# A change to a kernel

A Trainium2 kernel in raw Bass. Each change is traced through the code before it is run; then its result is given, and at the end why.

## The inputs

From the reference program:

~~~python
kernel_name = 'mk_adj_ffn_d1_adj_r2_58db5b'
~~~

The reference program's inputs, by name, type and shape:

~~~text
x: float32 [16, 512, 256]
adj: float32 [16, 512, 512]
L0_gnn_W1: float32 [512, 256]
L0_gnn_b1: float32 [512]
L0_gnn_gamma: float32 [512]
L0_gnn_beta: float32 [512]
L0_gnn_W2: float32 [256, 512]
L0_gnn_b2: float32 [256]
L0_ffn_router_w: float32 [256, 4]
L0_ffn_router_b: float32 [4]
L0_ffn_expert_w: float32 [4, 256, 256]
L0_ffn_expert_b: float32 [4, 256]
L0_ffn_out_w: float32 [256, 256]
L0_ffn_out_b: float32 [256]
L0_ffn_norm_w: float32 [256]
~~~

## The kernel

This version passes the check below. Parts that the changes do not touch are left out, as marked.

~~~python
from contextlib import ExitStack
import concourse.bass as bass
from concourse import mybir
ALU = mybir.AluOpType
ACT = mybir.ActivationFunctionType
F32 = mybir.dt.float32
F16 = mybir.dt.float16
BF16 = mybir.dt.bfloat16
I32 = mybir.dt.int32
X = mybir.AxisListType.X
P = 128
EPS_LN = 1e-5
EPS_RMS = 1e-6
XS = 2.0 ** 11
# ... lines 15 to 18 left out
def build(nc, x, adj, adjt, wrow, w1t, b1, gamma, beta, w2t, b2, rw, rb, ew, eb, ow, ob, nw, out):
    N, C, D = x.shape[0], adj.shape[1], x.shape[3]
    DH = w1t.shape[1]
    NE = ew.shape[1]
    CT, KD, KH = C // P, D // P, DH // P
    CG = 2
    assert (C, D, DH, NE) == (512, 256, 512, 4)
    with ExitStack() as ctx:
        def sb(name, shape, dt):
            return ctx.enter_context(nc.sbuf_tensor(name, shape, dt))
        def sem(name):
            return ctx.enter_context(nc.semaphore(name))
        bank = [ctx.enter_context(nc.psum_tensor(f"bank{i}", [P, 512], F32)) for i in range(8)]
        A1_BANK, D_BANK, A2_BANK, DEG_BANK = (0, 3), 2, (4, 1), 7
        DEG = slice(64, 64 + CT)
        A3_BANK, HNT_BANK, V_BANK, U_BANK, B3_BANK = (0, 3, 4, 1), (2, 0, 2, 0), (1, 2), (3, 4), (1, 2)
        XT_BANK, R_BANK, E_BANK, O_BANK = (5, 6), 7, (5, 6, 7, 5, 6, 7, 5, 6), (6, 7)
        MT_BANK, MB_BANK = 2, (3, 4, 3, 4)
# ... lines 37 to 44 left out
        ewh, ewl = sb("ewh", [P, KD, NE * D], F16), sb("ewl", [P, KD, NE * D], F16)
        owh, owl = sb("owh", [P, KD, D], F16), sb("owl", [P, KD, D], F16)
        rwh, rwl = sb("rwh", [P, KD, NE], F16), sb("rwl", [P, KD, NE], F16)
        gam, bet = sb("gam", [P, KH], F32), sb("bet", [P, KH], F32)
        b1b = sb("b1b", [P, DH], F32)
        nwb = sb("nwb", [P, D], F32)
        rbb = sb("rbb", [P, CT, NE], F32)
        ebcol = sb("ebcol", [P, NE * D // P], F32)
# ... lines 53 to 67 left out
        ksc = sb("ksc", [P, 8], F32)
        ident = sb("ident", [P, P], F32)
        ident16 = sb("ident16", [P, P], F16)
        one16 = sb("one16", [P, 1], F16)
        epsln, epsrms = sb("epsln", [P, CT], F32), sb("epsrms", [P, CT], F32)
        mhalf, mone = sb("mhalf", [P, CT], F32), sb("mone", [P, CT], F32)
        tri = sb("tri", [P, CT, NE, NE], F32)
        sel = sb("sel", [P, NE, P], F16)
# ... lines 76 to 78 left out
        xin = sb("xin", [P, CT, D], F32)
# ... lines 80 to 87 left out
        xn = sb("xn", [P, CT, D], F32)
        xsh, xsl = sb("xsh", [P, CT, D], F16), sb("xsl", [P, CT, D], F16)
        xb = sb("xb", [P, CT, D], F32)
# ... lines 91 to 103 left out
        x1 = sb("x1", [P, CT, D], F32)
# ... lines 105 to 107 left out
        x2 = sb("x2", [P, CT, D], F32)
        x2o = sb("x2o", [P, CT, D], F32)
        xth, xtl = sb("xth", [P, KD, C], F16), sb("xtl", [P, KD, C], F16)
        spare, spare_p = sb("spare", [P, 1], F32), sb("spare_p", [P, 1], F32)
        lg = sb("lg", [P, CT, NE], F32)
        ldf, tie, beat = (sb(n, [P, CT, NE, NE], F32) for n in ("ldf", "tie", "beat"))
        rank, lsel, arg, th, wt, mask = (sb(n, [P, CT, NE], F32) for n in ("rank", "lsel", "arg", "th", "wt", "mask"))
        lsum = sb("lsum", [P, CT], F32)
        silu = sb("silu", [P, 4, 512], F32)
        m16 = sb("m16", [P, CT, P], F16)
        mt16 = sb("mt16", [P, C], F16)
        comb = sb("comb", [P, KD, C], F32)
        cth, ctl = sb("cth", [P, KD, C], F16), sb("ctl", [P, KD, C], F16)
        y = sb("y", [P, CT, D], F32)
        ysq = sb("ysq", [P, D], F32)
        yms, yme, yrr = (sb(n, [P, CT], F32) for n in ("yms", "yme", "yrr"))
        yf = sb("yf", [P, CT, D], F32)
# ... lines 125 to 128 left out
        table_set, a_abs, b_abs, c_abs, a_hi, b_hi, c_hi = (
            sem(n) for n in ("table_set", "a_abs", "b_abs", "c_abs", "a_hi", "b_hi", "c_hi"))
        own, a_mag, b_mag, c_mag = (sem(n) for n in ("own", "a_mag", "b_mag", "c_mag"))
        a_scale, b_scale, c_scale = (sem(n) for n in ("a_scale", "b_scale", "c_scale"))
        a_lo, b_lo, c_lo, vb_dn = (sem(n) for n in ("a_lo", "b_lo", "c_lo", "vb_dn"))
        bw_rdy = sem("bw_rdy")
        x_in, adj_in, adjt_in, x1_st, out_st = sem("x_in"), sem("adj_in"), sem("adjt_in"), sem("x1_st"), sem("out_st")
        deg_rdy, a3_rdy, hnt_rdy = sem("deg_rdy"), sem("a3_rdy"), sem("hnt_rdy")
        a1_rdy, a2_rdy, v_rdy, u_rdy, b3_rdy = (sem(n) for n in ("a1_rdy", "a2_rdy", "v_rdy", "u_rdy", "b3_rdy"))
        xt_rdy, o_rdy = sem("xt_rdy"), sem("o_rdy")
        d_rdy, lg_rdy, mt_rdy = sem("d_rdy"), sem("lg_rdy"), sem("mt_rdy")
        mb_rdy = sem("mb_rdy")
        e_rdy = sem("e_rdy")
        a1_hi, relu_dn, hn_dn, hnt_hi, u_hi, x2_dn, sq_dn, xn_dn = (
            sem(n) for n in ("a1_hi", "relu_dn", "hn_dn", "hnt_hi", "u_hi", "x2_dn", "sq_dn", "xn_dn"))
        a2_hi, v_hi, xt_hi, ct_hi = (sem(n) for n in ("a2_hi", "v_hi", "xt_hi", "ct_hi"))
        xs_hi, th_dn, mt_cp = sem("xs_hi"), sem("th_dn"), sem("mt_cp")
        silu_dn = sem("silu_dn")
        h_made, ht_made, xs_lo, xstat, lg_dn, arg_dn, mask_dn = (
            sem(n) for n in ("h_made", "ht_made", "xs_lo", "xstat", "lg_dn", "arg_dn", "mask_dn"))
        d_step = sem("d_step")
        r_step = sem("r_step")
        a1_lo, z_dn, hbn_dn, hstat, hnt_lo, u_lo, x1_dn, ybn_dn, xbn_dn, yf_dn = (
            sem(n) for n in ("a1_lo", "z_dn", "hbn_dn", "hstat", "hnt_lo", "u_lo", "x1_dn", "ybn_dn", "xbn_dn", "yf_dn"))
# ... lines 153 to 172 stand in the diff
            sp.dma_start(wf[:, :, :], wrow).then_inc(wrow_in, 16)
            sp.dma_start(xin[:, :, :], x[0]).then_inc(x_in, 16)
            for dst, src in ((bet[:, :], beta), (gam[:, :], gamma),
                             (w2f[:, :, :], w2t.rearrange("(k p) f -> p k f", p=P))):
                sp.dma_start(dst, src).then_inc(b_in, 16)
            sp.dma_start(adjin[:, :, :], adj[0].rearrange("(t p) e -> p t e", p=P)).then_inc(adj_in, 16)
            for dst, src in ((w1f[:, :, :], w1t.rearrange("(k p) h -> p k h", p=P)),
                             (b1b[:, :], b1.to_broadcast([P, DH]))):
                sp.dma_start(dst, src).then_inc(a_in, 16)
            sp.dma_start(adjtin[:, :, :], adjt[0].rearrange("(t p) c -> p t c", p=P)).then_inc(adjt_in, 16)
            for dst, src in (
                (ewf[:, :, :].rearrange("p k (e h) -> p k e h", e=NE), ew.rearrange("(k p) e h -> p k e h", p=P)),
                (owf[:, :, :], ow.rearrange("(k p) h -> p k h", p=P)),
                (rwf[:, :, :], rw.rearrange("(k p) e -> p k e", p=P)),
                (ebcol[:, :], eb),
                (nwb[:, :], nw.to_broadcast([P, D])), (rbb[:, 0, :], rb.to_broadcast([P, NE])),
            ):
                sp.dma_start(dst, src).then_inc(c_in, 16)
            def body(sp, g, conv, ffn, late, prep):
                if prep:
                    sp.wait_ge(xn_dn, 4 * g + 4)
                    sp.dma_start(xin[:, :, :], x[g + 1]).then_inc(x_in, 16)
                    sp.wait_ge(h_made, g + 1)
                    sp.dma_start(adjin[:, :, :], adj[g + 1].rearrange("(t p) e -> p t e", p=P)).then_inc(adj_in, 16)
                    sp.wait_ge(ht_made, g + 1)
                    sp.dma_start(adjtin[:, :, :], adjt[g + 1].rearrange("(t p) c -> p t c", p=P)).then_inc(adjt_in, 16)
                if ffn:
                    f = g - 1
                    sp.wait_ge(x1_dn, 4 * f + 4)
                    sp.dma_start(out[f], x1[:, :, :]).then_inc(x1_st, 16)
                if conv:
                    sp.wait_ge(xn_dn, 4 * g + 4)
                    sp.dma_start(xb[:, :, :], xn[:, :, :]).then_inc(xn_kept, 16)
                if conv and not ffn:
                    sp.wait_ge(vb_dn, 1)
                    for part in range(3):
                        sp.dma_start(vbias[32 * part:32 * part + 1, :], vbparts[:, part, :]).then_inc(vb_row, 16)
                if ffn:
# ... lines 211 to 218 stand in the diff
            nc.gpsimd.memset(epsln[:, :], EPS_LN).then_inc(tables, 1)
            nc.gpsimd.memset(mhalf[:, :], -0.5).then_inc(tables, 1)
            nc.gpsimd.memset(mone[:, :], -1.0).then_inc(tables, 1)
            nc.gpsimd.memset(ident16[:, :], 0.0).then_inc(tables, 1)
            nc.gpsimd.memset(ident[:, :], 0.0).then_inc(tables, 1)
            nc.gpsimd.memset(tri[:, :, :, :], 1.0).then_inc(tables, 1)
            nc.gpsimd.memset(epsrms[:, :], EPS_RMS).then_inc(tables, 1)
            nc.gpsimd.memset(mags[:, :], 0.0).then_inc(tables, 1)
            nc.gpsimd.memset(ones4[:, :], 1.0).then_inc(tables, 1)
            nc.gpsimd.memset(ones[:, :], 1.0).then_inc(tables, 1)
            nc.gpsimd.memset(sel[:, :, :], 0.0).then_inc(tables, 1)
            nc.gpsimd.memset(vbias[:, :], 0.0).then_inc(tables, 1)
            nc.gpsimd.memset(m16[:, :, :], 0.0).then_inc(tables, 1)
            nc.gpsimd.memset(one16[:, :], 1.0).then_inc(tables, 1)
            gp.wait_ge(tables, 14)
            for m in (ident16, ident):
                gp.affine_select(out=m[:, :], in_=m[:, :], compare_op=ALU.not_equal, fill=1.0, base=0,
                                 pattern=[[-1, P]], channel_multiplier=1).then_inc(tables, 1)
            gp.affine_select(out=tri[:, :, :, :], in_=tri[:, :, :, :], compare_op=ALU.is_gt, fill=0.0, base=0,
                             pattern=[[0, CT], [1, NE], [-1, NE]], channel_multiplier=0).then_inc(tables, 1)
            for i, part in enumerate((0, NE)):
                gp.wait_ge(tables, 17 + i)
                gp.affine_select(out=sel[:, :, :], in_=sel[:, :, :], compare_op=ALU.not_equal, fill=1.0, base=-part,
# ... lines 242 to 250 left out
            ALL = slice(0, CT)
            def split_w():
# ... lines 253 to 258 left out
                gp.wait_ge(wp_dn, 3)
                tt(wr2[:, :, :], wr1[:, :, :], wparts[:, :, :, 1], ALU.subtract).then_inc(wp_dn, 1)
                gp.wait_ge(wp_dn, 4)
                nc.gpsimd.tensor_copy(wparts[:, :, :, 2], wr2[:, :, :]).then_inc(wp_dn, 1)
                gp.wait_ge(wp_dn, 5)
            def prep_x(g, again=True):
                if again:
                    gp.wait_ge(d_rdy, g)
                root(xstat, xmv, xve, xrs, xnm, xnb, xrs_st, g, 4, 0, ALL, 1, 1)
                if not again:
                    split_w()
                nc.gpsimd.tensor_copy(wcur[:, :, :], wparts[:, g, :, :]).then_inc(w_cur, 1)
            def add_x(g):
                gp.wait_ge(xn_kept, 16 * g + 16)
                gp.dma_start(xb[:, :, :], x[g], accum_op=ALU.add).then_inc(xb_x, 16)
            def add_b2(g):
                gp.wait_ge(xb_x, 16 * g + 16)
                tt(spare_p[:, :], mone[:, 0:1], mone[:, 0:1], ALU.mult)
                gp.dma_start(xb[:, :, :], b2, accum_op=ALU.add).then_inc(xb_dn, 16)
            def add_x2(f):
                gp.wait_ge(x2_dn, 4 * f + 4)
# ... lines 280 to 296 stand in the diff
                    add_x2(f)
                if conv and ffn:
                    add_x(g)
                if conv:
                    for t in range(CT):
                        root(hstat, hmv, hve, hrs, hnm, hnb, hrs_st, g, 16, 4 * t, slice(t, t + 1), 4, t + 1)
                    if not ffn:
# ... lines 304 to 320 stand in the diff
            def prep_x(g, tiles, again=True):
                if tiles[0] == 0:
                    act.wait_ge(xrs_st, 4 * g + 4)
                    if again:
                        act.wait_ge(xn_kept, 16 * g)
                        act.wait_ge(xs_lo, g)
                for t in tiles:
                    af(xn[:, t, :], xin[:, t, :], ACT.Identity, bias=xnb[:, t:t + 1],
                       scale=xrs[:, t:t + 1]).then_inc(xn_dn, 1)
            def prep_x_hi(g, again=True):
                act.wait_ge(xn_dn, 4 * g + 4)
                if again:
                    act.wait_ge(a1_rdy, 2 * g)
                af(xsh[:, :, :], xn[:, :, :], ACT.Copy, scale=XS).then_inc(xs_hi, 1)
            act.wait_ge(tables, 1)
            af(ysq[:, 0:1], epsln[:, 0:1], ACT.Silu).then_inc(table_set, 1)
            def flat3(t):
                return t[:, :, :].rearrange("p k n -> p (k n)")
            def setup_abs_a():
                act.wait_ge(a_in, 32)
                af(absbuf[:, 0, :], flat3(w1f), ACT.Abs).then_inc(a_abs, 1)
# ... lines 342 to 363 left out
            def expert(act, f, i):
# ... lines 365 to 367 left out
                af(silu[:, i % 4, :], bank[E_BANK[i]][:, :], ACT.Silu, bias=ebcol[:, i:i + 1],
                   scale=ksc[:, 2:3]).then_inc(silu_dn, 1)
# ... lines 370 to 375 left out
            def norm_h(act, g, t):
                act.wait_ge(hrs_st, 16 * g + 4 * t + 4)
                af(hn[:, t, :], r[:, t, :], ACT.Identity, bias=hnb[:, t:t + 1],
                   scale=hrs[:, t:t + 1]).then_inc(hn_dn, 1)
# ... lines 380 to 390 left out
            def squares(act, f, j):
                act.wait_ge(y_dn, 2 * f + j + 1)
                for t in range(CG * j, CG * j + CG):
                    if t > 0:
                        act.wait_ge(sq_dn, 4 * f + t)
                    af(ysq[:, :], y[:, t, :], ACT.Square, scale=D ** -0.5, accum_out=yms[:, t:t + 1]).then_inc(sq_dn, 1)
# ... lines 397 to 402 left out
            def x2_part(act, f, j):
                act.wait_ge(yrs_st, 8 * f + 4 * j + 4)
                for t in range(CG * j, CG * j + CG):
                    af(x2[:, t, :], x1[:, t, :], ACT.Identity, bias=ynb[:, t:t + 1],
                       scale=yrs[:, t:t + 1]).then_inc(x2_dn, 1)
            def body(act, g, conv, ffn, late, prep):
# ... lines 409 to 494 left out
                if conv:
                    v_part(act, g, 1)
                if conv:
                    for e in range(CT):
                        if e % CG == 0:
                            act.wait_ge(u_rdy, 2 * g + e // CG + 1)
                        af(uh[:, e, :], bank[U_BANK[e // CG]][:, D * (e % CG):D * (e % CG) + D], ACT.Copy,
                           scale=be[:, e:e + 1]).then_inc(u_hi, 1)
                if conv and not ffn:
# ... lines 504 to 513 stand in the diff
            TT, TS, STT = v.tensor_tensor, v.tensor_scalar, v.scalar_tensor_tensor
            count = [0]
            def done(ins):
                count[0] += 1
# ... lines 518 to 524 stand in the diff
                    dve.wait_ge(u_rdy, 2 * g)
                TS(h16[:, :, :], adjin[:, :, :], 0.0, None, ALU.not_equal).then_inc(h_made, 1)
            def prep_ht(g):
                dve.wait_ge(adjt_in, 16 * g + 16)
                TS(ht16[:, :, :], adjtin[:, :, :], 0.0, None, ALU.not_equal).then_inc(ht_made, 1)
            def prep_x_stats(g):
                dve.wait_ge(x_in, 16 * g + 16)
                for t in range(CT):
                    v.bn_stats(xbn[:, t, :], xin[:, t, :]).then_inc(xbn_dn, 1)
            def prep_x_aggr(g, again=True):
# ... lines 535 to 538 left out
                for t in range(CT):
                    ins = v.bn_aggr(xmv[:, t, :], xbn[:, t, :])
                ins.then_inc(xstat, 1)
            def prep_x_lo(g):
                dve.wait_ge(xs_hi, g + 1)
                STT(xsl[:, :, :], xn[:, :, :], XS, xsh[:, :, :], ALU.mult, ALU.subtract).then_inc(xs_lo, 1)
# ... lines 545 to 586 left out
            def setup_bias(src, n, col, scale, parts, s_dn):
                done(TS(bval[:, 0:n], src[:, :], wsc[:, col:col + 1], scale, ALU.mult, ALU.mult))
                for part in range(3):
                    ins = v.tensor_copy(parts[:, part, :], bval[:, 0:n])
# ... lines 591 to 655 left out
            def y_part(f, j):
                dve.wait_ge(o_rdy, 2 * f + j + 1)
                if j == 0:
                    dve.wait_ge(x2o_dn, 16 * f + 16)
                s = slice(CG * j, CG * j + CG)
                STT(y[:, s, :], bank[O_BANK[j]][:, :].rearrange("p (t d) -> p t d", t=CG), ksc[:, 3:4], x2o[:, s, :],
                    ALU.mult, ALU.add).then_inc(y_dn, 1)
            def a1_part(g, j):
                dve.wait_ge(a1_hi, 4 * g + CG * j + CG)
                for e in range(CG * j, CG * j + CG):
                    STT(a1l[:, e, :], bank[A1_BANK[j]][:, D * (e % CG):D * (e % CG) + D], be[:, e:e + 1], a1h[:, e, :],
                        ALU.mult, ALU.subtract).then_inc(a1_lo, 1)
            def d_vector(g):
                dve.wait_ge(d_rdy, g + 1)
                v.reduce_sum(dsum[:, :], bank[D_BANK][:, 0:CT * 4].rearrange("p (t w) -> p t w", w=4)[:, :, 0:3],
                             X).then_inc(d_step, 1)
                dve.wait_ge(d_step, 6 * g + 1)
                TS(dclip[:, :], dsum[:, :], 1.2e-38, None, ALU.max).then_inc(d_step, 1)
                dve.wait_ge(d_step, 6 * g + 2)
                v.reciprocal(drec[:, :], dclip[:, :]).then_inc(d_step, 1)
                dve.wait_ge(d_step, 6 * g + 3)
                STT(dn[:, :], dsum[:, :], 0.0, drec[:, :], ALU.is_gt, ALU.mult).then_inc(d_step, 1)
                dve.wait_ge(d_step, 6 * g + 4)
                TS(dna[:, :], dn[:, :], ksc[:, 0:1], None, ALU.mult).then_inc(d_step, 1)
            def route(f):
                dve.wait_ge(lg_rdy, f + 1)
                STT(lg[:, :, :], bank[R_BANK][:, 0:CT * NE].rearrange("p (t e) -> p t e", e=NE), ksc[:, 4:5],
                    rbb[:, :, :], ALU.mult, ALU.add).then_inc(lg_dn, 1)
                dve.wait_ge(lg_dn, f + 1)
# ... lines 685 to 693 stand in the diff
                STT(lsel[:, :, :], rank[:, :, :], 1.5, lg[:, :, :], ALU.is_lt, ALU.mult).then_inc(r_step, 1)
                dve.wait_ge(r_step, 9 * f + 5)
                v.reduce_sum(lsum[:, :], lsel[:, :, :], X).then_inc(r_step, 1)
                dve.wait_ge(r_step, 9 * f + 6)
                STT(arg[:, :, :], lsum[:, :].unsqueeze(2).to_broadcast([P, CT, NE]), -0.5, lg[:, :, :],
                    ALU.mult, ALU.add).then_inc(arg_dn, 1)
            def make_mask(f):
                dve.wait_ge(th_dn, f + 1)
                TS(wt[:, :, :], th[:, :, :], 0.5, 0.5, ALU.mult, ALU.add).then_inc(r_step, 1)
                dve.wait_ge(r_step, 9 * f + 7)
                STT(mask[:, :, :], rank[:, :, :], 1.5, wt[:, :, :], ALU.is_lt, ALU.mult).then_inc(r_step, 1)
                dve.wait_ge(r_step, 9 * f + 8)
                v.tensor_copy(m16[:, :, 0:NE], mask[:, :, :]).then_inc(r_step, 1)
                dve.wait_ge(r_step, 9 * f + 9)
                TT(m16[:, :, NE:2 * NE], mask[:, :, :], m16[:, :, 0:NE], ALU.subtract).then_inc(mask_dn, 1)
            def finish(q, tiles, last, again):
                if again and tiles[0] == 0:
                    dve.wait_ge(out_st, 32 * q)
                for t in tiles:
                    dve.wait_ge(rr_st, 2 * q + (4 if last and t >= CG else 2))
                    STT(yf[:, t, :], y[:, t, :], yrr[:, t:t + 1], nwb[:, :], ALU.mult, ALU.mult).then_inc(yf_dn, 1)
            def x1_half(g, j, again):
                if j == 0:
                    dve.wait_ge(xb_dn, 16 * g + 16)
                    dve.wait_ge(d_step, 6 * g + 6)
                    if again:
                        dve.wait_ge(x1_st, 16 * g)
                dve.wait_ge(b3_rdy, 2 * g + j + 1)
                for t in range(CG * j, CG * j + CG):
                    STT(x1[:, t, :], bank[B3_BANK[j]][:, D * (t % CG):D * (t % CG) + D],
                        dnb[:, t:t + 1], xb[:, t, :], ALU.mult, ALU.add).then_inc(x1_dn, 1)
            def stats_x1(g, j):
                for t in range(CG * j, CG * j + CG):
                    dve.wait_ge(x1_dn, 4 * g + t + 1)
                    v.bn_stats(ybn[:, t, :], x1[:, t, :]).then_inc(ybn_dn, 1)
                dve.wait_ge(ybn_dn, 4 * g + CG * j + CG)
                v.memset(spare[:, :], 0.0)
                for t in range(CG * j, CG * j + CG):
                    ins = v.bn_aggr(ymv[:, t, :], ybn[:, t, :])
                ins.then_inc(ystat, 1)
# ... lines 734 to 738 left out
            def body(dve, g, conv, ffn, late, prep):
# ... lines 740 to 851 left out
                if conv:
                    hnt_part(g, 3)
                    if not ffn:
                        largest(c_turn, slice(EX, RW + 1), 2, c_top)
                    v_part(g, 0)
                    if not ffn:
                        prep_x_stats(g + 1)
                        prep_x_aggr(g + 1)
                if ffn:
                    ct_part(f, 0)
                    ct_part(f, 1)
                if conv:
                    v_part(g, 1)
                    if not ffn:
# ... lines 866 to 872 stand in the diff
                        if e % CG == 0:
# ... lines 874 to 886 stand in the diff
            def three(outp, lh, ll, rh, rl, first, last):
                mm(outp, lh, rh, start=first, stop=False)
                mm(outp, lh, rl, start=False, stop=False)
                return mm(outp, ll, rh, start=False, stop=last)
            def beta_w2():
                pe.wait_ge(b_in, 48)
                for m in range(D // P):
                    for k in range(KH):
                        ins = mm(bank[6][:, m:m + 1], w2f[:, k, :].rearrange("p (n m) -> p m n", m=D // P)[:, m, :], bet[:, k:k + 1],
                                 start=(k == 0), stop=(k == KH - 1))
                ins.then_inc(bw_rdy, 1)
            def turn_mags(s_mag, cols, i, s_turn):
                pe.wait_ge(s_mag, 1)
                nc.tensor.transpose(bank[5][0:cols.stop - cols.start, P * i:P * i + P], mags[:, cols],
                                    ident[:, :]).then_inc(s_turn, 1)
            def spread_max(s_top, n, i, s_max):
                pe.wait_ge(s_top, 1)
                mm(bank[5][:, 384 + 8 * i:384 + 8 * i + n], ones4[0:n, :], topd[0:n, i, 0:n],
                   start=True, stop=True).then_inc(s_max, 1)
            def expert_half(f, i):
                if i == 2:
                    pe.wait_ge(lg_dn, f + 1)
                if i >= 3:
                    pe.wait_ge(silu_dn, 8 * f + i - 2)
                for k in range(KD):
                    ins = three(bank[E_BANK[i]][:, :], ewh[:, k, P * i:P * i + P], ewl[:, k, P * i:P * i + P],
                                xth[:, k, :], xtl[:, k, :], k == 0, k == KD - 1)
                ins.then_inc(e_rdy, 1)
            def transposed_mask(f):
                pe.wait_ge(mask_dn, f + 1)
                for t in range(CT):
                    ins = nc.tensor.transpose(bank[MT_BANK][:, 0:256].bitcast(F16)[:, P * t:P * t + P],
# ... lines 919 to 928 left out
            def transposed_h(g, t):
# ... lines 930 to 932 left out
                for k in range(KH):
                    ins = nc.tensor.transpose(bank[HNT_BANK[t]][:, P * k:P * k + P], hn[:, t, P * k:P * k + P], ident[:, :])
                ins.then_inc(hnt_rdy, 1)
            def v_tile(g, t):
# ... lines 937 to 941 left out
                for k in range(KH):
                    ins = three(b, hnth[:, t, P * k:P * k + P], hntl[:, t, P * k:P * k + P], w2h[:, k, :], w2l[:, k, :],
# ... lines 944 to 946 left out
            def out_product(f, j):
                pe.wait_ge(ct_lo, 2 * f + j + 1)
                for t in range(CG * j, CG * j + CG):
                    b = bank[O_BANK[j]][:, D * (t % CG):D * (t % CG) + D]
                    for k in range(KD):
                        ins = three(b, cth[:, k, P * t:P * t + P], ctl[:, k, P * t:P * t + P], owh[:, k, :], owl[:, k, :],
                                    k == 0, k == KD - 1)
                ins.then_inc(o_rdy, 1)
            def incidence(g, banks, weights, hi, lo, s_lo, per, s_rdy):
                def part(e, ks):
                    b = bank[banks[e // CG]][:, D * (e % CG):D * (e % CG) + D]
                    for k in ks:
                        mm(b, weights[:, k, P * e:P * e + P], hi[:, k, :], start=(k == 0), stop=False)
                        ins = mm(b, weights[:, k, P * e:P * e + P], lo[:, k, :], start=False, stop=(k == CT - 1))
                    return ins
# ... lines 962 to 982 left out
            def body(pe, g, conv, ffn, late, prep):
                f = g - 1
                if conv:
# ... lines 986 to 1013 left out
                    for t in range(CT):
                        for k in range(CT):
                            ins = mm(bank[D_BANK][:, 4 * t:4 * t + 3], ht16[:, k, P * t:P * t + P], wcur[:, k, :],
# ... lines 1017 to 1023 left out
                if ffn:
                    for j in range(2):
                        pe.wait_ge(x2_dn, 4 * f + CG * j + CG)
                        for k in range(KD):
                            for t in range(CG):
                                ins = nc.tensor.transpose(bank[XT_BANK[j]][:, 256 * k + P * t:256 * k + P * t + P],
# ... lines 1030 to 1035 left out
                if ffn:
# ... lines 1037 to 1039 left out
                    for t in range(CT):
                        for k in range(KD):
                            ins = three(bank[R_BANK][:, NE * t:NE * t + NE], xth[:, k, P * t:P * t + P],
# ... lines 1043 to 1048 left out
                if conv:
                    if not ffn:
                        pe.wait_ge(a_lo, 1)
                    for t in range(CT):
                        for k in range(KD):
                            if t == 0:
                                pe.wait_ge(a2_lo, 2 * g + k + 1)
                            ins = three(bank[A3_BANK[t]][:, :], a2h[:, k, P * t:P * t + P], a2l[:, k, P * t:P * t + P],
# ... lines 1057 to 1079 left out
                    pe.wait_ge(vb_row, 48)
                if conv:
                    v_tile(g, 0)
                    transposed_h(g, 2)
                    v_tile(g, 1)
                    transposed_h(g, 3)
                    v_tile(g, 2)
                if conv:
                    if not ffn:
                        turn_mags(c_mag, slice(EX, RW + 1), 2, c_turn)
# ... lines 1090 to 1105 stand in the diff
    import concourse.bacc as bacc
    from concourse.bass_utils import run_bass_kernel_spmd
    def arr(a):
        return np.ascontiguousarray(a)
    def by_partition(a):
        return arr(a.reshape(n, c // P, P, d).transpose(0, 2, 1, 3))
    def repeated(a):
        return arr(np.broadcast_to(np.asarray(a).reshape(1, 1, d), (P, c // P, d)))
    x, adj = np.asarray(x), np.asarray(adj)
    n, c, d = x.shape
# ... lines 1116 to 1142 left out
~~~

## The check

Each version is built for the chip and then run in the instruction-level simulator with its race detector on. The run must end, and the outputs must be finite and agree with the reference within bounds. A version can fail by a data race, a semaphore race, a deadlock, NaN or inf, wrong values, a read of memory that it has not written, or a refusal by the build. The simulator fills memory that was never written with NaN and refuses most reads of bytes that still belong to an earlier tile.

## Change 1, to the kernel above

~~~diff
--- before.py
+++ after.py
@@ -153,20 +153,25 @@
         ystat, be_max, be_dn = sem("ystat"), sem("be_max"), sem("be_dn")
         a2_lo, v_lo, xt_lo, ct_lo, y_dn = (sem(n) for n in ("a2_lo", "v_lo", "xt_lo", "ct_lo", "y_dn"))
         comb_st = sem("comb_st")
+        last_ob, last_sum, last_w, last_dn, last_st = (
+            sem(n) for n in ("last_ob", "last_sum", "last_w", "last_dn", "last_st"))
         xrs_st, yrs_st = sem("xrs_st"), sem("yrs_st")
         hrs_st = sem("hrs_st")
         rr_st = sem("rr_st")
         xn_kept, xb_x, xb_dn = sem("xn_kept"), sem("xb_x"), sem("xb_dn")
         w_cur, x2o_set, x2o_dn = sem("w_cur"), sem("x2o_set"), sem("x2o_dn")
-        def steps(eng, body):
+        LAST = N - 1
+        def silu_e(e):
+            return silu[:, 2 * (e % 2):2 * (e % 2) + 2, :]
+        T_E, T_XT, T_R, T_MB, T_O, T_ROW = (1, 2, 5), (5, 0), (3, 4), ((6, 7), (0, 3)), (6, 7), CG * P
+        def steps(eng, body, tail):
             body(eng, 0, conv=True, ffn=False, late=False, prep=True)
             body(eng, 1, conv=True, ffn=True, late=False, prep=True)
             body(eng, 2, conv=True, ffn=True, late=True, prep=True)
             with eng.Fori(3, N - 1) as g:
                 body(eng, g, conv=True, ffn=True, late=True, prep=True)
             body(eng, N - 1, conv=True, ffn=True, late=True, prep=False)
-            body(eng, N, conv=False, ffn=True, late=True, prep=False)
-            body(eng, N + 1, conv=False, ffn=False, late=True, prep=False)
+            tail(eng)
         block = ctx.enter_context(nc.Block())
         @block.sync
         def _(sp):
@@ -211,8 +216,17 @@
                     if late:
                         sp.wait_ge(y_dn, 2 * f)
                     sp.dma_start(x2o[:, :, :], ob).then_inc(x2o_set, 16)
-            steps(sp, body)
-            sp.wait_ge(out_st, 32 * N)
+            def tail(sp):
+                sp.wait_ge(xn_dn, 4 * N)
+                sp.dma_start(xin[:, :, :], ob).then_inc(last_ob, 16)
+                sp.wait_ge(last_dn, CG)
+                sp.dma_start(out[LAST][:, 0:CG, :], xn[:, 0:CG, :]).then_inc(last_st, 16)
+                for t in range(CG, CT):
+                    sp.wait_ge(last_dn, t + 1)
+                    sp.dma_start(out[LAST][:, t:t + 1, :], xn[:, t:t + 1, :]).then_inc(last_st, 16)
+            steps(sp, body, tail)
+            sp.wait_ge(out_st, 32 * LAST)
+            sp.wait_ge(last_st, 16 * (1 + CG))
         @block.gpsimd
         def _(gp):
             tt = nc.gpsimd.tensor_tensor
@@ -280,17 +294,23 @@
                 gp.wait_ge(x2o_set, 16 * f + 16)
                 tt(spare_p[:, :], mone[:, 0:1], mone[:, 0:1], ALU.mult)
                 gp.dma_start(x2o[:, :, :], x2[:, :, :], accum_op=ALU.add).then_inc(x2o_dn, 16)
+            def roots_y(f, s, k):
+                gp.wait_ge(sq_dn, 4 * f + s.stop)
+                tt(yme[:, s], yms[:, s], epsrms[:, s], ALU.add).then_inc(rr_st, 1)
+                gp.wait_ge(rr_st, 2 * f + k + 1)
+                tt(yrr[:, s], yme[:, s], mhalf[:, s], ALU.pow).then_inc(rr_st, 1)
+            def add_yf(q, j):
+                s = slice(CG * j, CG * j + CG)
+                gp.wait_ge(yf_dn, 4 * q + CG * j + CG)
+                if j == 0:
+                    gp.wait_ge(x1_st, 16 * q + 16)
+                gp.dma_start(out[q][:, s, :], yf[:, s, :], accum_op=ALU.add).then_inc(out_st, 16)
             prep_x(0, again=False)
             def body(gp, g, conv, ffn, late, prep):
                 f, q = g - 1, g - 2
                 if late:
                     for j in range(2):
-                        s = slice(CG * j, CG * j + CG)
-                        gp.wait_ge(yf_dn, 4 * q + CG * j + CG)
-                        if j == 0:
-                            gp.wait_ge(x1_st, 16 * q + 16)
-                        gp.dma_start(out[q][:, s, :], yf[:, s, :],
-                                     accum_op=ALU.add).then_inc(out_st, 16)
+                        add_yf(q, j)
                 if prep and ffn:
                     prep_x(g + 1)
                 if ffn:
@@ -304,17 +324,28 @@
                         add_x(g)
                         prep_x(g + 1)
                     add_b2(g)
-                if ffn:
-                    for j in range(1 if conv else 2):
-                        s = ALL if conv else slice(CG * j, CG * j + CG)
-                        gp.wait_ge(sq_dn, 4 * f + s.stop)
-                        tt(yme[:, s], yms[:, s], epsrms[:, s], ALU.add).then_inc(rr_st, 1)
-                        gp.wait_ge(rr_st, 2 * f + 2 * j + 1)
-                        tt(yrr[:, s], yme[:, s], mhalf[:, s], ALU.pow).then_inc(rr_st, 1)
+                if ffn and prep:
+                    roots_y(f, ALL, 0)
                 if conv:
                     for j in range(2):
                         root(ystat, ymv, yve, yrs, ynm, ynb, yrs_st, g, 8, 4 * j, slice(CG * j, CG * j + CG), 2, j + 1)
-            steps(gp, body)
+            def tail(gp):
+                gp.wait_ge(x2_dn, 4 * LAST + 4)
+                gp.wait_ge(last_ob, 16)
+                tt(spare_p[:, :], mone[:, 0:1], mone[:, 0:1], ALU.mult)
+                gp.dma_start(xin[:, :, :], x2[:, :, :], accum_op=ALU.add).then_inc(x2o_dn, 16)
+                roots_y(LAST - 1, ALL, 0)
+                for j in range(2):
+                    add_yf(LAST - 1, j)
+                s = slice(0, T_ROW)
+                for e in range(1, NE):
+                    gp.wait_ge(comb_st, 7 * LAST + e + 1)
+                    if e > 1:
+                        gp.wait_ge(last_sum, e - 1)
+                    tt(comb[:, :, s], comb[:, :, s], silu_e(e)[:, :, s], ALU.add).then_inc(last_sum, 1)
+                for j in range(2):
+                    roots_y(LAST, slice(CG * j, CG * j + CG), 2 * j)
+            steps(gp, body, tail)
         @block.scalar
         def _(act):
             af = nc.scalar.activation
@@ -504,10 +535,65 @@
                     prep_x(g + 1, range(CT))
                     prep_x_hi(g + 1)
                     setup_hi(c_scale, ((rwf, rwh, RW), (owf, owh, OW)), c_hi)
-                if ffn:
+                if ffn and prep:
                     squares(act, f, 0)
                     squares(act, f, 1)
-            steps(act, body)
+            def last_experts(act, h, e):
+                c = slice(T_ROW * h, T_ROW * h + T_ROW)
+                act.wait_ge(e_rdy, 8 * LAST + 4 * h + e + 1)
+                if e >= 2:
+                    if h == 0:
+                        act.wait_ge(comb_st, 7 * LAST + 1)
+                        if e == 3:
+                            act.wait_ge(last_sum, 1)
+                    else:
+                        act.wait_ge(comb_st, 7 * LAST + 4 + (1 if e == 2 else 3))
+                for m in range(2):
+                    i = 2 * e + m
+                    b = bank[T_E[(4 * h + e) % 3]][:, T_ROW * m:T_ROW * m + T_ROW]
+                    af(silu[:, i % 4, c], b, ACT.Silu, bias=ebcol[:, i:i + 1], scale=ksc[:, 2:3]).then_inc(silu_dn, 1)
+            def last_xt(act, h):
+                act.wait_ge(xt_rdy, 2 * LAST + h + 1)
+                af(xth[:, :, T_ROW * h:T_ROW * h + T_ROW],
+                   bank[T_XT[h]][:, :].rearrange("p (k c) -> p k c", k=KD), ACT.Copy, scale=XS).then_inc(xt_hi, 1)
+            def last_tanh(act, h):
+                s = slice(CG * h, CG * h + CG)
+                act.wait_ge(arg_dn, LAST + h + 1)
+                af(th[:, s, :], arg[:, s, :], ACT.Tanh).then_inc(th_dn, 1)
+            def last_mask(act, h):
+                act.wait_ge(mt_rdy, LAST + h + 1)
+                af(mt16[:, T_ROW * h:T_ROW * h + T_ROW], bank[T_R[h]][:, 0:P].bitcast(F16), ACT.Copy).then_inc(mt_cp, 1)
+            def last_ct(act, h):
+                if h == 0:
+                    act.wait_ge(last_sum, 3)
+                else:
+                    act.wait_ge(comb_st, 7 * LAST + 11)
+                c = slice(T_ROW * h, T_ROW * h + T_ROW)
+                af(cth[:, :, c], comb[:, :, c], ACT.Copy, scale=ksc[:, 5:6]).then_inc(ct_hi, 1)
+            def tail(act):
+                x2_part(act, LAST, 0)
+                last_xt(act, 0)
+                x2_part(act, LAST, 1)
+                last_xt(act, 1)
+                squares(act, LAST - 1, 0)
+                squares(act, LAST - 1, 1)
+                last_experts(act, 0, 0)
+                last_tanh(act, 0)
+                last_experts(act, 0, 1)
+                last_tanh(act, 1)
+                last_mask(act, 0)
+                last_experts(act, 0, 2)
+                last_experts(act, 0, 3)
+                last_mask(act, 1)
+                last_experts(act, 1, 0)
+                last_experts(act, 1, 1)
+                last_ct(act, 0)
+                last_experts(act, 1, 2)
+                last_experts(act, 1, 3)
+                last_ct(act, 1)
+                squares(act, LAST, 0)
+                squares(act, LAST, 1)
+            steps(act, body, tail)
         @block.vector
         def _(dve):
             v = nc.vector
@@ -518,7 +604,7 @@
                 ins.then_inc(own, 1)
                 dve.wait_ge(own, count[0])
             def flat(t):
-                return t[:, :, :, :].rearrange("p t e j -> p (t e j)")
+                return t.rearrange("p t e j -> p (t e j)")
             def prep_h(g, again=True):
                 dve.wait_ge(adj_in, 16 * g + 16)
                 if again:
@@ -685,9 +771,9 @@
                 TT(ldf[:, :, :, :], lg[:, :, :].unsqueeze(2).to_broadcast([P, CT, NE, NE]),
                    lg[:, :, :].unsqueeze(3).to_broadcast([P, CT, NE, NE]), ALU.subtract).then_inc(r_step, 1)
                 dve.wait_ge(r_step, 9 * f + 1)
-                STT(flat(tie), flat(ldf), 0.0, flat(tri), ALU.is_ge, ALU.mult).then_inc(r_step, 1)
+                STT(flat(tie[:, :, :, :]), flat(ldf[:, :, :, :]), 0.0, flat(tri[:, :, :, :]), ALU.is_ge, ALU.mult).then_inc(r_step, 1)
                 dve.wait_ge(r_step, 9 * f + 2)
-                STT(flat(beat), flat(ldf), 0.0, flat(tie), ALU.is_gt, ALU.max).then_inc(r_step, 1)
+                STT(flat(beat[:, :, :, :]), flat(ldf[:, :, :, :]), 0.0, flat(tie[:, :, :, :]), ALU.is_gt, ALU.max).then_inc(r_step, 1)
                 dve.wait_ge(r_step, 9 * f + 3)
                 v.reduce_sum(rank[:, :, :], beat[:, :, :, :], X).then_inc(r_step, 1)
                 dve.wait_ge(r_step, 9 * f + 4)
@@ -866,7 +952,7 @@
                         setup_scale_c()
                 if prep and ffn:
                     prep_x_lo(g + 1)
-                if ffn:
+                if ffn and prep:
                     y_part(f, 0)
                 if conv:
                     for e in range(CT):
@@ -874,13 +960,111 @@
                             dve.wait_ge(u_hi, 4 * g + e + CG)
                         STT(ul[:, e, :], bank[U_BANK[e // CG]][:, D * (e % CG):D * (e % CG) + D],
                             be[:, e:e + 1], uh[:, e, :], ALU.mult, ALU.subtract).then_inc(u_lo, 1)
-                if ffn:
+                if ffn and prep:
                     y_part(f, 1)
                 if prep:
                     prep_h(g + 1)
                     if not ffn:
                         prep_x_lo(g + 1)
-            steps(dve, body)
+            def last_route(h):
+                s = slice(CG * h, CG * h + CG)
+                step = 9 * LAST + 6 * h
+                dve.wait_ge(lg_rdy, LAST + h + 1)
+                STT(lg[:, s, :], bank[T_R[h]][:, 0:CG * NE].rearrange("p (t e) -> p t e", e=NE), ksc[:, 4:5],
+                    rbb[:, s, :], ALU.mult, ALU.add).then_inc(lg_dn, 1)
+                dve.wait_ge(lg_dn, LAST + h + 1)
+                TT(ldf[:, s, :, :], lg[:, s, :].unsqueeze(2).to_broadcast([P, CG, NE, NE]),
+                   lg[:, s, :].unsqueeze(3).to_broadcast([P, CG, NE, NE]), ALU.subtract).then_inc(r_step, 1)
+                dve.wait_ge(r_step, step + 1)
+                STT(flat(tie[:, s, :, :]), flat(ldf[:, s, :, :]), 0.0, flat(tri[:, s, :, :]), ALU.is_ge, ALU.mult).then_inc(r_step, 1)
+                dve.wait_ge(r_step, step + 2)
+                STT(flat(beat[:, s, :, :]), flat(ldf[:, s, :, :]), 0.0, flat(tie[:, s, :, :]), ALU.is_gt, ALU.max).then_inc(r_step, 1)
+                dve.wait_ge(r_step, step + 3)
+                v.reduce_sum(rank[:, s, :], beat[:, s, :, :], X).then_inc(r_step, 1)
+                dve.wait_ge(r_step, step + 4)
+                STT(lsel[:, s, :], rank[:, s, :], 1.5, lg[:, s, :], ALU.is_lt, ALU.mult).then_inc(r_step, 1)
+                dve.wait_ge(r_step, step + 5)
+                v.reduce_sum(lsum[:, s], lsel[:, s, :], X).then_inc(r_step, 1)
+                dve.wait_ge(r_step, step + 6)
+                STT(arg[:, s, :], lsum[:, s].unsqueeze(2).to_broadcast([P, CG, NE]), -0.5, lg[:, s, :],
+                    ALU.mult, ALU.add).then_inc(arg_dn, 1)
+            def last_mask(h):
+                s = slice(CG * h, CG * h + CG)
+                step = 9 * LAST + 6 + 3 * h
+                dve.wait_ge(th_dn, LAST + h + 1)
+                TS(wt[:, s, :], th[:, s, :], 0.5, 0.5, ALU.mult, ALU.add).then_inc(r_step, 1)
+                dve.wait_ge(r_step, step + 7)
+                STT(mask[:, s, :], rank[:, s, :], 1.5, wt[:, s, :], ALU.is_lt, ALU.mult).then_inc(r_step, 1)
+                dve.wait_ge(r_step, step + 8)
+                v.tensor_copy(m16[:, s, 0:NE], mask[:, s, :]).then_inc(r_step, 1)
+                dve.wait_ge(r_step, step + 9)
+                TT(m16[:, s, NE:2 * NE], mask[:, s, :], m16[:, s, 0:NE], ALU.subtract).then_inc(mask_dn, 1)
+            def last_xt(h):
+                c = slice(T_ROW * h, T_ROW * h + T_ROW)
+                dve.wait_ge(xt_hi, 2 * LAST + h + 1)
+                STT(xtl[:, :, c], bank[T_XT[h]][:, :].rearrange("p (k c) -> p k c", k=KD), XS, xth[:, :, c],
+                    ALU.mult, ALU.subtract).then_inc(xt_lo, 1)
+            def last_weigh(h, e):
+                c = slice(T_ROW * h, T_ROW * h + T_ROW)
+                m = bank[T_MB[h][e // 2]][:, T_ROW * (e % 2):T_ROW * (e % 2) + T_ROW]
+                dve.wait_ge(mb_rdy, 4 * LAST + 4 * h + e + 1)
+                dve.wait_ge(silu_dn, 8 * LAST + 8 * h + 2 * e + 2)
+                dst = comb if e == 0 else silu_e(e)
+                TT(dst[:, :, c], silu_e(e)[:, :, c], m.unsqueeze(1).to_broadcast([P, KD, T_ROW]),
+                   ALU.mult).then_inc(comb_st, 1)
+            def last_add(e):
+                c = slice(T_ROW, 2 * T_ROW)
+                dve.wait_ge(comb_st, 7 * LAST + 4 + 2 * e)
+                TT(comb[:, :, c], comb[:, :, c], silu_e(e)[:, :, c], ALU.add).then_inc(comb_st, 1)
+            def last_ct(h):
+                c = slice(T_ROW * h, T_ROW * h + T_ROW)
+                dve.wait_ge(ct_hi, 2 * LAST + h + 1)
+                STT(ctl[:, :, c], comb[:, :, c], ksc[:, 5:6], cth[:, :, c], ALU.mult, ALU.subtract).then_inc(ct_lo, 1)
+            def last_y(h):
+                s = slice(CG * h, CG * h + CG)
+                dve.wait_ge(o_rdy, 2 * LAST + h + 1)
+                if h == 0:
+                    dve.wait_ge(x2o_dn, 16 * LAST + 16)
+                STT(y[:, s, :], bank[T_O[h]][:, :].rearrange("p (t d) -> p t d", t=CG), ksc[:, 3:4], xin[:, s, :],
+                    ALU.mult, ALU.add).then_inc(y_dn, 1)
+                dve.wait_ge(y_dn, 2 * LAST + h + 1)
+                TT(xb[:, s, :], y[:, s, :], nwb[:, :].unsqueeze(1).to_broadcast([P, CG, D]), ALU.mult).then_inc(last_w, 1)
+            def last_out(h):
+                dve.wait_ge(last_w, h + 1)
+                dve.wait_ge(rr_st, 2 * LAST + 2 * h + 2)
+                for t in range(CG * h, CG * h + CG):
+                    STT(xn[:, t, :], xb[:, t, :], yrr[:, t:t + 1], x1[:, t, :], ALU.mult, ALU.add).then_inc(last_dn, 1)
+            def tail(dve):
+                x1_half(LAST, 0, True)
+                stats_x1(LAST, 0)
+                x1_half(LAST, 1, True)
+                stats_x1(LAST, 1)
+                y_part(LAST - 1, 0)
+                y_part(LAST - 1, 1)
+                last_xt(0)
+                last_xt(1)
+                last_route(0)
+                last_route(1)
+                last_mask(0)
+                last_mask(1)
+                finish(LAST - 1, (0, 1), False, True)
+                finish(LAST - 1, (2, 3), False, False)
+                for e in range(NE):
+                    last_weigh(0, e)
+                last_weigh(1, 0)
+                last_weigh(1, 1)
+                last_add(1)
+                last_ct(0)
+                last_weigh(1, 2)
+                last_add(2)
+                last_weigh(1, 3)
+                last_add(3)
+                last_y(0)
+                last_ct(1)
+                last_out(0)
+                last_y(1)
+                last_out(1)
+            steps(dve, body, tail)
         @block.tensor
         def _(pe):
             mm = nc.tensor.matmul
@@ -1090,16 +1274,96 @@
                     v_tile(g, 3)
                     if not ffn:
                         spread_max(c_top, 4, 2, c_max)
-                if ffn:
+                if ffn and prep:
                     out_product(f, 0)
                 if conv:
                     incidence(g, U_BANK, h16, vh, vl, v_lo, 2, u_rdy)
-                if ffn:
+                if ffn and prep:
                     out_product(f, 1)
                 if conv:
                     incidence(g, B3_BANK, ht16, uh, ul, u_lo, 4, b3_rdy)
+            def last_turn(h):
+                pe.wait_ge(x2_dn, 4 * LAST + CG * h + CG)
+                for k in range(KD):
+                    for t in range(CG):
+                        ins = nc.tensor.transpose(bank[T_XT[h]][:, 256 * k + P * t:256 * k + P * t + P],
+                                                  x2[:, CG * h + t, P * k:P * k + P], ident[:, :])
+                ins.then_inc(xt_rdy, 1)
+            def last_router(h):
+                pe.wait_ge(xt_lo, 2 * LAST + h + 1)
+                for t in range(CG):
+                    for k in range(KD):
+                        c = slice(T_ROW * h + P * t, T_ROW * h + P * t + P)
+                        ins = three(bank[T_R[h]][:, NE * t:NE * t + NE], xth[:, k, c], xtl[:, k, c], rwh[:, k, :],
+                                    rwl[:, k, :], k == 0, k == KD - 1)
+                ins.then_inc(lg_rdy, 1)
+            def last_experts(h, e):
+                u = 4 * h + e
+                c = slice(T_ROW * h, T_ROW * h + T_ROW)
+                if u < 3:
+                    pe.wait_ge(x1_dn, 4 * N)
+                else:
+                    pe.wait_ge(silu_dn, 8 * LAST + 2 * (u - 3) + 2)
+                for m in range(2):
+                    i = 2 * e + m
+                    b = bank[T_E[u % 3]][:, T_ROW * m:T_ROW * m + T_ROW]
+                    for k in range(KD):
+                        ins = three(b, ewh[:, k, P * i:P * i + P], ewl[:, k, P * i:P * i + P], xth[:, k, c], xtl[:, k, c],
+                                    k == 0, k == KD - 1)
+                ins.then_inc(e_rdy, 1)
+            def last_turn_mask(h):
+                pe.wait_ge(mask_dn, LAST + h + 1)
+                for t in range(CG):
+                    ins = nc.tensor.transpose(bank[T_R[h]][:, 0:P].bitcast(F16)[:, P * t:P * t + P],
+                                              m16[:, CG * h + t, :], ident16[:, :])
+                ins.then_inc(mt_rdy, 1)
+            def last_rows(h):
+                pe.wait_ge(mt_cp, LAST + h + 1)
+                if h == 0:
+                    pe.wait_ge(y_dn, 2 * LAST)
+                for e in range(NE):
+                    mm(bank[T_MB[h][e // 2]][:, T_ROW * (e % 2):T_ROW * (e % 2) + T_ROW], sel[:, e, :],
+                       mt16[:, T_ROW * h:T_ROW * h + T_ROW], start=True, stop=True).then_inc(mb_rdy, 1)
+            def last_out(h):
+                def part(first):
+                    for t in range(CG):
+                        b = bank[T_O[h]][:, D * t:D * t + D]
+                        c = slice(T_ROW * h + P * t, T_ROW * h + P * t + P)
+                        for k in range(KD):
+                            if first:
+                                mm(b, cth[:, k, c], owh[:, k, :], start=(k == 0), stop=False)
+                                mm(b, cth[:, k, c], owl[:, k, :], start=False, stop=False)
+                            else:
+                                ins = mm(b, ctl[:, k, c], owh[:, k, :], start=False, stop=(k == KD - 1))
+                    if not first:
+                        ins.then_inc(o_rdy, 1)
+                pe.wait_ge(ct_hi, 2 * LAST + h + 1)
+                part(True)
+                pe.wait_ge(ct_lo, 2 * LAST + h + 1)
+                part(False)
+            def tail(pe):
+                out_product(LAST - 1, 0)
+                out_product(LAST - 1, 1)
+                last_turn(0)
+                last_turn(1)
+                last_router(0)
+                last_experts(0, 0)
+                last_experts(0, 1)
+                last_router(1)
+                last_experts(0, 2)
+                last_turn_mask(0)
+                last_experts(0, 3)
+                last_rows(0)
+                last_turn_mask(1)
+                last_experts(1, 0)
+                last_rows(1)
+                last_experts(1, 1)
+                last_experts(1, 2)
+                last_experts(1, 3)
+                last_out(0)
+                last_out(1)
             pe.wait_ge(tables, 19)
-            steps(pe, body)
+            steps(pe, body, tail)
 def kernel(x, adj, L0_gnn_W1, L0_gnn_b1, L0_gnn_gamma, L0_gnn_beta, L0_gnn_W2, L0_gnn_b2, L0_ffn_router_w,
            L0_ffn_router_b, L0_ffn_expert_w, L0_ffn_expert_b, L0_ffn_out_w, L0_ffn_out_b, L0_ffn_norm_w):
     import numpy as np
~~~

### Trace

1. The hunks in order.
 - Semaphores: `last_ob`, `last_sum`, `last_w`, `last_dn`, `last_st` are added. `T_E`, `T_XT`, `T_R`, `T_MB`, `T_O` name PSUM banks. The two drain bodies become `tail`.
 - SP: `xin` is loaded with `ob`; `xn` is stored to `out[LAST]`.
 - Pool: an accumulate of `x2` into `xin`, `roots_y`, `add_yf`, and three `comb` adds over columns 0:256.
 - ACT: per-half experts, tanh, mask copy, `cth`, squares.
 - DVE: `flat` takes an AP; per-half routing, weighing, adds, y and output.
 - PE: per-half transposes, router, experts, mask rows and `last_out`.
 - The `ffn` blocks gain `and prep`, moving some work of f = N-2 from body N-1 into the tail.

2. Do the moved blocks keep their counts? Body N-1 has `prep=False`, so squares, `roots_y`, `y_part` and `out_product` for LAST-1 are skipped there and occur once each in the tails. In `roots_y(LAST-1, ALL, 0)` the wait `2 * f + k + 1` is met by its first increment. `finish(LAST-1, ...)` waits `out_st` at 32(LAST-1). Body N-1 adds q = N-3, which is the last of LAST-1 pairs. These counts meet.

3. Does `r_step` fit its constants? `last_route(0)` makes six increments, from 9L to 9L+6. `last_route(1)` starts from step 9L+6 and ends at 9L+12. `last_mask(0)` has step 9L+6; its first operation gives 9L+13, which is `step + 7`. It ends at 9L+15. `last_mask(1)` has step 9L+9, and its first operation gives 9L+16. Exact.

4. Does `comb_st` protect the `silu` slots? The four `last_weigh(0, e)` give 7L+1 to 7L+4. Then `last_weigh(1,0)` gives 5, `last_weigh(1,1)` 6, `last_add(1)` 7, weigh 8, add 9, weigh 10, add 11 (each over 7L). The add waits are 4+2e = 6, 8, 10. ACT expert (0,2) overwrites slots 0 and 1 after 7L+1, the read of e=0. Expert (0,3) overwrites slots 2 and 3 after `last_sum` 1, Pool's add of e=1. Expert (1,2) waits for 5, (1,3) for 7, and `last_ct(1)` for 11. Pool's columns 0:256 and the DVE's 256:512 are disjoint. No overwrite is early.

5. Can the queues wait in a ring? PE `last_turn_mask(0)` needs DVE `last_mask(0)`, which follows `last_route(1)`, which needs `last_router(1)`; that is earlier on PE. `last_tanh(0)` and `last_tanh(1)` come behind experts 0 and 1 only. ACT expert (0,2) needs `last_weigh(0,0)`, hence `last_rows(0)`, which on PE follows experts (0,3). That is u=3, needing only `silu_dn` 8L+2. DVE `finish` before `last_weigh` needs `rr_st`, from squares placed early on ACT. DVE `last_y(0)` precedes `last_ct(1)`, and needs PE `last_out(0)`, which needs only `last_ct(0)` and PE experts (1,3); u=7 waits for 8L+10. No ring.

6. Are reused banks free? Bank 5 goes from `T_XT[0]` to u=2; `last_router(0)` had already waited on `xt_lo`. Banks 1 and 2 wait on `x1_dn` 4N. Banks 6 and 7 for the rows wait on `y_dn` 2L. For `last_rows(1)`, bank 0 is freed by `xt_lo` in `last_router(1)`, and bank 3 by the first `mt_cp`. Banks 6 and 7 for `last_out` follow `ct_hi`, which follows `last_sum` 3 and thus the last h=0 weigh. Ordered.

7. SBUF reuse. `xin` takes `ob` after all `xn_dn`, whose chain includes the statistics reads. Pool accumulates after `last_ob`, and DVE reads after `x2o_dn` 16L+16. `xb` is overwritten on DVE after its readers signalled `x1_dn`, which `stats_x1` waited on. `xn` is overwritten after `xb_dn`, which implies that the copy out of it landed. Every new read finds written bytes.

8. Accumulation flags in the small groups. In `last_experts` each `m` half finishes both k before the next half starts. `last_router` likewise finishes t=0 before t=1. `last_rows` uses single matmuls with start and stop, which clear bits but leave the other half's data intact. All three are sound.

9. Is `last_out` sound in the same way? `part(True)` runs over t inside one bank: `b = bank[T_O[h]][:, D * t:D * t + D]`. For h=0, bank 6:
 - t=0, columns 0:256: k=0 starts, then `owl`, then k=1 twice. This group is left open (`stop=False`).
 - t=1, columns 256:512: `start=(k == 0)` is true again, in the same bank and over all 128 partitions.
 
 The Trainium skill's PSUM page states that a first matmul clears the written bits of the whole 2 KiB bank on the quadrants it writes, leaving the data, and that a later matmul without the flag overwrites where the bit is clear. So t=1's start clears the bits of columns 0:256, while t=0's partial sum still sits there.

10. Followed onward: `part(False)` for t=0, k=0 issues `mm(b, ctl[:, k, c], owh[:, k, :], start=False, ...)`. The bits of 0:256 are clear, so this product overwrites the high sum; k=1 then adds to it. Columns 0:256 end as ctl·owh alone. For t=1 no start follows its own, so columns 256:512 are complete. The `ct_lo` wait between the parts orders this and does not restore bits. The original `out_product` ran `three` to completion per t, so no group was open at the next start. For h=1, bank 7 repeats the loss.

11. Effect: `last_y` reads the bank and adds `xin`. Token tiles 0 and 2 of the last graph get only the rounding residue of the expert product. Their `y`, root mean square and `out[LAST]` rows are finite but lack essentially the whole output projection.

12. Weighing: waits, banks and slots traced in steps 2 to 7 show no earlier failure. The bit clear in `last_out` is certain on every schedule, since PE writes land in issue order. The forecast is finite, wrong values in half of the last graph's tiles.

Verdict before the run: it gives wrong values (chance of passing: 5 in 100).

### Result

The version failed with a data race.

~~~text
PsumBankConflict: PSUM bank conflict (core 0): DVE READ(bank6) and the earlier PE WRITE(bank6) both use PSUM bank 6, partitions 0-31, and nothing orders them: the earlier instruction is PE instruction #5554 and engine DVE is only synchronized with PE instructions through #5553.
Prior Instruction I-4474 :  PE Matmult out=[dt.float32@bank6_set+256:[[512, 128], [1, 256]]] in=[dt.float16@mt16_set:[[512, 128], [1, 256]], dt.float16@sel_set+128:[[512, 128], [1, 128]]] start_tensor_calc=True stop_tensor_calc=True tile_size=(128, 128) tile_position=(0, 0)  update:S[mb_rdy]++1
Current Instruction I-2411 : DVE TensorTensor wait:S[silu_dn]>=122 out=[dt.float32@comb_set:[[1024, 128], [512, 2], [1, 256]]] in=[dt.float32@silu_set:[[2048, 128], [512, 2], [1, 256]], dt.float32@bank6_set:[[512, 128], [0, 2], [1, 256]]] op=AluOpType.mult  update:S[comb_st]++1
~~~

## Trying a fix

DVE `last_weigh(0, 0)` reads bank 6, columns 0:256, with nothing ordering it against PE #5554, the `sel_set+128` product of e=1 into `bank6_set+256`. `last_rows` increments `mb_rdy` per row, two rows share a bank, and `mb_rdy` at 4 * LAST + 4 * h + e + 1 counts only through row e, here #5553. Disjoint columns do not separate engines in one bank and quadrant. The same slip stands at e=2 and in h=1, banks 7 and 0; on bank 3 only the `mb_rdy` count is short. The wait must count both rows of the bank; one line covers all four. Separately, steps 9 and 10 hold: `last_out` starts t=1 while t=0 is open, clearing its written bits, in banks 6 and 7. Each tile's group must close before the next starts.

~~~diff
--- before.py
+++ after.py
@@ -1008,5 +1008,5 @@
                 c = slice(T_ROW * h, T_ROW * h + T_ROW)
                 m = bank[T_MB[h][e // 2]][:, T_ROW * (e % 2):T_ROW * (e % 2) + T_ROW]
-                dve.wait_ge(mb_rdy, 4 * LAST + 4 * h + e + 1)
+                dve.wait_ge(mb_rdy, 4 * LAST + 4 * h + 2 * (e // 2) + 2)
                 dve.wait_ge(silu_dn, 8 * LAST + 8 * h + 2 * e + 2)
                 dst = comb if e == 0 else silu_e(e)
@@ -1326,20 +1326,16 @@
                        mt16[:, T_ROW * h:T_ROW * h + T_ROW], start=True, stop=True).then_inc(mb_rdy, 1)
             def last_out(h):
-                def part(first):
-                    for t in range(CG):
-                        b = bank[T_O[h]][:, D * t:D * t + D]
-                        c = slice(T_ROW * h + P * t, T_ROW * h + P * t + P)
-                        for k in range(KD):
-                            if first:
-                                mm(b, cth[:, k, c], owh[:, k, :], start=(k == 0), stop=False)
-                                mm(b, cth[:, k, c], owl[:, k, :], start=False, stop=False)
-                            else:
-                                ins = mm(b, ctl[:, k, c], owh[:, k, :], start=False, stop=(k == KD - 1))
-                    if not first:
-                        ins.then_inc(o_rdy, 1)
                 pe.wait_ge(ct_hi, 2 * LAST + h + 1)
-                part(True)
-                pe.wait_ge(ct_lo, 2 * LAST + h + 1)
-                part(False)
+                for t in range(CG):
+                    b = bank[T_O[h]][:, D * t:D * t + D]
+                    c = slice(T_ROW * h + P * t, T_ROW * h + P * t + P)
+                    for k in range(KD):
+                        mm(b, cth[:, k, c], owh[:, k, :], start=(k == 0), stop=False)
+                        mm(b, cth[:, k, c], owl[:, k, :], start=False, stop=False)
+                    if t == 0:
+                        pe.wait_ge(ct_lo, 2 * LAST + h + 1)
+                    for k in range(KD):
+                        ins = mm(b, ctl[:, k, c], owh[:, k, :], start=False, stop=(k == KD - 1))
+                ins.then_inc(o_rdy, 1)
             def tail(pe):
                 out_product(LAST - 1, 0)
~~~

The new targets are 4 * LAST + 2, 4, 6 and 8, all reached by `last_rows`, which never waits between the rows of one half, so no ring appears. Every weigh then follows both writers of its bank. In `last_out` the high products of t=0 still run before `ct_lo`, and no group is open at the next start; `o_rdy` keeps its count. The remaining risk is a later race in the tail that the first message hid; the printed waits show none. Chance of passing: 86 in 100.

The patched version passed the check.

The run confirms that the two hunks together clear the bank conflict and give values within bounds; neither ran alone, and no chip run was made. The patch cures both faults. It gives up one overlap: in each half, the high products of the second token tile now follow the `ct_lo` wait, so that part of the split of `last_out` is taken back. The try's sentence that each tile's group must close before the next starts is stricter than the PSUM page's rule for the chip: by that page two groups in disjoint columns may be open together if only the first matmul issued in the bank and quadrant carries the start flag, because the second group then finds its bits clear and overwrites. That form was not run. The printed code shows no other place to mend.

## Why change 1 failed

The deciding rule is in both the message and the Trainium skill's PSUM page: engines must be ordered by bank and quadrant, not by address. Before the change, `MB_BANK` gave each expert's row its own entry, likely a whole bank per row, so that one count of `mb_rdy` covered the bank's writer; those lines are left out.

The second fault rests on the rule of step 9, from the same page: no starting matmul may fall inside an accumulation group that is still open in its bank and quadrant.

A chip would be exposed to the first fault too: the page says overlapping accesses raise `PSUM_COLLISION` and mostly give the reader wrong data. No chip run is shown, and the two need not overlap every time.

The trace in hindsight. Step 8 is right about the accumulation flags, and single matmuls do "leave the other half's data intact". It looks at PE alone, however, and neither it nor another step asks who reads one half while PE writes the other. Step 6 tested only when the banks of the rows become free, and step 4 counted `comb_st` without `mb_rdy`. Setting `e + 1` beside `T_MB[h][e // 2]` shows that the wait is met after the first of two writes to the bank. Step 12's "no earlier failure" was therefore wrong, and the forecast named the wrong kind of failure.

The accumulation fault of steps 9 to 11 follows from the skill page's rule on the first matmul's clear, though the run stopped before reaching it. The patched version lacks it: each token tile's group is complete before the next one starts, and it passed.

To carry over. When a change packs two matmul outputs into one PSUM bank, check that the other engine's wait covers the last write to that bank, not only the columns read. Also check that no second starting matmul falls inside an open accumulation group there.
